# A change to a kernel

A Trainium2 kernel in raw Bass. Each change is traced through the code before it is run; then its result is given, and at the end why.

## The inputs

The reference program's inputs, by name, type and shape:

~~~text
x: float32 [3125, 160]
src: int32 [103125]
dst: int32 [103125]
edge_attr_4: float32 [103125, 4]
edge_attr_64: float32 [103125, 64]
node_vec1: float32 [3125, 1]
L0_gnn_lin1_ws: float32 [64, 64]
L0_gnn_lin1_wv: float32 [32, 32]
L0_gnn_fc_w1: float32 [64, 64]
L0_gnn_fc_w2: float32 [64, 224]
L0_gnn_sc_ws: float32 [64, 96]
L0_gnn_sc_wv: float32 [32, 32]
L0_gnn_lin2_ws: float32 [96, 96]
L0_gnn_lin2_wv: float32 [128, 32]
L1_gnn_W1: float32 [64, 64]
L1_gnn_W2: float32 [32, 64]
L1_gnn_W3: float32 [64, 32]
L1_gnn_W4: float32 [32, 32]
L1_gnn_W5: float32 [32, 32]
L1_gnn_Ws: float32 [64, 64]
L1_gnn_Wv: float32 [32, 32]
~~~

## The kernel

This version passes the check below. Parts that the changes do not touch are left out, as marked.

~~~python
import numpy as np
from contextlib import ExitStack
import concourse.bass as bass
from concourse import mybir
F32 = mybir.dt.float32
I32 = mybir.dt.int32
ALU = mybir.AluOpType
ACT = mybir.ActivationFunctionType
AXX = mybir.AxisListType.X
RMAX = bass.bass_isa.ReduceOp.max
P = 128
N = 3125
E = 103125
NT = -(-N // P)
NPAD = NT * P
S_CH, V_CH = 64, 32
VC = 3 * V_CH
D = S_CH + VC
W_N = 2 * S_CH + 3 * V_CH
S_OUT = 96
PRE = S_OUT + VC
TILES = 7
CHUNKS = ((0, 4), (4, 7))
GROUP = TILES * P
UNROLL = 4
GROUPS = -(-E // GROUP)
ITERS = GROUPS // UNROLL
# ... lines 28 to 30 left out
SHORT = tuple(tuple(u == UNROLL - 1 and REAL <= a for a, b in CHUNKS) for u in range(UNROLL))
# ... lines 32 to 35 left out
WIN = 32
# ... lines 37 to 43 left out
PLANES = tuple(n // WIN for n in SUM_N)
S_ALL, V_ALL = S_OUT + S_CH, 2 * VC
assert S_OUT == VC
ROWS = (S_OUT, D // 2)
# ... lines 48 to 50 left out
ROOTS = (0, 18, NT)
BY_ACT = 12
PIECES = ((0, 2), (BY_ACT, 15), (2, 5), (15, 18), (5, 8), (18, 22), (8, BY_ACT), (22, NT))
THIRD = 3
PICKED = ((2,), (0, 2))
MORE_AT = ((), (0,1,2))
PICK_ROWS = ((2,), (0, 1, 2))
PERIOD = 3
# ... lines 59 to 71 stand in the diff
          fc1, fc2, big0, big0_scale, l1_pair, l1_pair_scale, l1_out, l1_out_scale, out):
    table = [nc.dram_tensor(f"node_table_{l}", (NPAD, D), F32, kind="Internal").ap() for l in range(2)]
    first_rows = nc.dram_tensor("first_rows", (P, RAW * D), F32, kind="Internal").ap()
    x_v = x.rearrange("(n p) c -> p n c", p=P)
    out_v = out.rearrange("(n p) c -> p n c", p=P)
    table_v = [t.rearrange("(n p) c -> p n c", p=P) for t in table]
    ctx = ExitStack()
    with ctx:
# ... lines 80 to 83 left out
        def sem(name):
            return ctx.enter_context(nc.semaphore(name))
        acc0_all = sb("acc0", [P, 2, ACC_W])
        acc0 = acc0_all[0:ROWS[0], :, :]
        acc1 = sb("acc1", [P, 2, ACC_W])
        acc = (acc0, acc1[0:ROWS[1], :, :])
        hT = acc1[:, :, 0:NPAD]
        X = sb("X", [P, NT, D])
        H = sb("H", [P, NT, D])
# ... lines 93 to 98 left out
        first = sb("first", [P, GROUPS])
        least = sb("least", [P, 2, GROUPS])
        both = sb("both", [P, 2, GROUPS])
# ... lines 102 to 106 left out
        zero = sb("zero", [P, 1])
        pool_sb = sb("pool_sb", [P, 2])
        eps_col = sb("eps_col", [P, 1])
        warm = sb("warm", [P, 1])
        ident_sb = sb("ident_sb", [P, P])
        iota_sb = sb("iota_sb", [P, WIN])
# ... lines 113 to 115 left out
        lin = sb("lin", [P, S_ALL + V_ALL])
        lin_k = sb("lin_k", [P, S_ALL + V_ALL])
        raw_stats = sb("raw_stats", [P, RAW, 6])
        raw_var = sb("raw_var", [P, RAW, 2])
        raw_k = sb("raw_k", [P, RAW])
# ... lines 121 to 126 left out
        big0_sb = sb("big0_sb", [P, PLANES[0], PRE])
# ... lines 128 to 144 left out
        raw = prod[:, 1, :, :].rearrange("p t c -> p (t c)")[:, 0:RAW * (D + 1)].rearrange("p (t c) -> p t c", c=D + 1)
        rawT = work[:, 0:2 * HID].rearrange("p (s c n) -> p s c n", c=2, n=P)
        blank = prod[:, 0, :, :].rearrange("p t c -> p (t c)")[:, 0:HID]
        big0_k = prod[:, 0, :, :].rearrange("p t c -> p (t c)")[:, 0:PLANES[0] * PRE].rearrange("p (m c) -> p m c", c=PRE)
# ... lines 149 to 151 left out
        sums = ps("sums", [P, 2, 512])
        mixed = ps("mixed", [P, 512])
        hot = mixed[:, 0:TILES * WIN].rearrange("p (t n) -> p t n", n=WIN)
        steps = mixed[:, TILES * WIN:(TILES + 1) * WIN]
        wanted = mixed[:, 512 - P:512]
        BANKS = 4
        CHUNK_N = [slice(c, min(c + 512, NPAD)) for c in range(0, NPAD, 512)]
        batches = [range(b, b + BATCH) for b in range(0, NT, BATCH)]
        x_in = [sem(f"x_in{b}") for b in range(len(batches))]
        dst_in = sem("dst_in")
        lin_in = sem("lin_in")
        a_in = sem("a_in")
        src_in = sem("src_in")
        src_seen = sem("src_seen")
# ... lines 166 to 172 stand in the diff
        raw_ready = sem("raw_ready")
        raw_turned = sem("raw_turned")
        rawT_ready = sem("rawT_ready")
        raw_done = sem("raw_done")
        first_ready = sem("first_ready")
        first_out = sem("first_out")
        first_landed = sem("first_landed")
        first_back = sem("first_back")
        edges_in = sem("edges_in")
        iota_in = sem("iota_in")
# ... lines 183 to 185 left out
        big0_in = sem("big0_in")
# ... lines 187 to 196 left out
        h0_ready = sem("h0_ready")
        hT_turned = sem("hT_turned")
        hT_ready = sem("hT_ready")
        lin_done = sem("lin_done")
# ... lines 201 to 212 stand in the diff
        pool_seen = sem("pool_seen")
        acc1_clear = sem("acc1_clear")
        node0_done = sem("node0_done")
        sig_ready = sem("sig_ready")
# ... lines 217 to 240 left out
        def load_named(sp, layer, it):
            n = len(PICK_ROWS[layer])
            sp.dma_start(named[:, 0:n, :].rearrange("p u e -> p (u e)"),
                         (src_rows0, src_rows1)[layer][bass.ds(it, 1), :].to_broadcast([P, n * P])).then_inc(named_in[layer], 16)
        def spread(dve, tiles, n, stats_done, var_done):
            for t in tiles:
                last = nc.vector.bn_stats(stats[:, t, :], X[:, t, :])
            last.then_inc(stats_done, 1)
            dve.wait_ge(stats_done, n + 1)
            for t in tiles:
                last = nc.vector.bn_aggr(mean_var[:, t, :], stats[:, t, :])
            last.then_inc(var_done, 1)
        def root(act, tiles, n, var_done, root_done):
            at = slice(tiles[0], tiles[-1] + 1)
            act.wait_ge(var_done, n + 1)
            nc.scalar.activation(rstd[:, at], mean_var[:, at, 1], ACT.Sqrt, bias=eps_col[:, 0:1]).then_inc(root_done, 1)
        def invert(dve, tiles, n, root_done, half_done, ready):
# ... lines 258 to 261 left out
            nc.vector.scalar_tensor_tensor(out=shift[:, at], in0=mean_var[:, at, 0], scalar=-1.0, in1=rstd[:, at],
                                           op0=ALU.mult, op1=ALU.mult).then_inc(ready, 1)
        def normalise(t, ready):
            nc.scalar.activation(H[:, t, :], X[:, t, :], ACT.Relu, scale=rstd[:, t:t + 1], bias=shift[:, t:t + 1]).then_inc(ready, 1)
        class Steps:
            def __init__(self, dve, done):
                self.dve, self.done, self.n = dve, done, 0
            def __call__(self, ins):
                self.n += 1
                ins.then_inc(self.done, 1)
                self.dve.wait_ge(self.done, self.n)
        def sync_head(sp):
            for b, tiles in enumerate(batches):
                sp.dma_start(X[:, tiles[0]:tiles[-1] + 1, :], x_v[:, tiles[0]:tiles[-1] + 1, :]).then_inc(x_in[b], 16)
                if b == 2:
                    sp.dma_start(dst[:], dst_idx).then_inc(dst_in, 16)
            sp.dma_start(src[:, RAW:], src_idx[:, RAW:]).then_inc(src_in, 16)
            sp.dma_start(fc1_sb[:], fc1).then_inc(edges_in, 16)
            sp.dma_start(fc2_sb[:], fc2).then_inc(edges_in, 16)
            load_feat(sp, 0, 0)
# ... lines 282 to 320 stand in the diff
            act.dma_start(lin[:], lin_sc).then_inc(lin_in, 16)
            act.dma_start(lin_k[:], lin_sc_scale).then_inc(lin_in, 16)
            act.dma_start(a_col[:], node_vec).then_inc(a_in, 16)
            act.dma_start(src[:, 0:RAW], src_idx[:, 0:RAW]).then_inc(src_first, 16)
            act.dma_start(iota_sb[:], iota).then_inc(iota_in, 16)
            act.wait_ge(zero_set, 1)
            nc.scalar.activation(warm[:], zero[:], ACT.Sqrt)
            root(act, batches[0], 0, var_step, root_done)
            for t in range(NT):
# ... lines 330 to 333 left out
                if t in ROOT_AT:
                    n = 1 + ROOT_AT.index(t)
# ... lines 336 to 339 left out
        def turn_out(act, t):
            act.wait_ge(hT_turned, t + 1)
            nc.scalar.activation(hT[:, :, t * P:(t + 1) * P], sums[:, t % 2, 0:2 * P].rearrange("p (c n) -> p c n", c=2),
                                 ACT.Copy).then_inc(hT_ready, 1)
        def vector_head(dve):
            then = Steps(dve, setup_step)
            by_group = dst[:].rearrange("p (g t) -> p g t", t=TILES)
            def rows(tiles):
                for t in tiles:
                    dve.wait_ge(lin_done, t + 1)
                    nc.vector.tensor_scalar(H[:, t, :], banks[:, t % BANKS, 0:D], a_col[:, t:t + 1], None,
                                            ALU.mult).then_inc(rows_ready, 1)
# ... lines 352 to 357 left out
            nc.vector.memset(zero[:], 0.0).then_inc(zero_set, 1)
            spread_batch(0)
            dve.wait_ge(lin_in, 48)
            nc.vector.tensor_tensor(lin[:], lin[:], lin_k[:], ALU.mult).then_inc(lin_ready, 1)
# ... lines 362 to 364 left out
            rows(range(0, 1))
            invert_batch(1)
            rows(range(1, 2))
            spread_batch(2)
            rows(range(2, 4))
# ... lines 370 to 372 left out
            then(nc.vector.tensor_reduce(least[:, 0, :], by_group, AXX, ALU.min))
            nc.vector.tensor_scalar(least[:, 0, :], least[:, 0, :], -1.0, None, ALU.mult).then_inc(least_ready, 1)
            rows(range(4, 7))
            spread_batch(3)
            rows(range(7, 9))
            invert_batch(3)
            rows(range(9, 12))
# ... lines 380 to 399 stand in the diff
                                         dst[:].rearrange("p (g t) -> p g t", t=TILES),
                                         first[:].unsqueeze(2).to_broadcast(wide), ALU.subtract))
# ... lines 402 to 411 stand in the diff
            last.then_inc(raw_step, 1)
            dve.wait_ge(raw_step, 2)
# ... lines 414 to 458 stand in the diff
                    if t >= 2:
                        pe.wait_ge(rawT_ready, t - 1)
                    nc.tensor.transpose(sums[:, t % 2, 0:P], raw[:, t, 0:P], ident_sb[:])
                    nc.tensor.transpose(sums[:, t % 2, P:2 * P], raw[:, t, D - P:D], ident_sb[:]).then_inc(raw_turned, 1)
                if t >= 1:
                    u = t - 1
                    pe.wait_ge(rawT_ready, u + 1)
                    if u >= BANKS:
                        pe.wait_ge(first_ready, u - BANKS + 1)
                    for c, (of, cols) in enumerate(((slice(S_OUT, S_ALL), slice(0, S_CH)),
                                                    (slice(S_ALL, S_ALL + VC), slice(S_CH, D)))):
# ... lines 470 to 475 stand in the diff
        def tensor_head(pe):
            pe.wait_ge(blank_set, 1)
            for i in range(5):
                last = nc.tensor.matmul(hid_ps[:], blank[:, 0:P], blank, start=True, stop=True)
            last.then_inc(blank_used, 1)
            pe.wait_ge(lin_ready, 1)
            for t in range(NT + 1):
                if t < NT:
# ... lines 484 to 486 left out
                    nc.tensor.transpose(sums[:, t % 2, 0:P], H[:, t, 0:P], ident_sb[:])
                    nc.tensor.transpose(sums[:, t % 2, P:2 * P], H[:, t, D - P:D], ident_sb[:]).then_inc(hT_turned, 1)
                if t >= 1:
# ... lines 490 to 493 left out
                    for c, (of, cols) in enumerate(((slice(S_OUT, S_ALL), slice(0, S_CH)),
                                                    (slice(S_ALL, S_ALL + VC), slice(S_CH, D)))):
                        last = nc.tensor.matmul(banks[:, u % BANKS, cols], hT[:, c, u * P:(u + 1) * P], lin[:, of],
                                                start=True, stop=True)
                    last.then_inc(lin_done, 1)
            pe.wait_ge(rows_ready, NT)
        class Layer:
            pass
        def edge_layer(layer):
            L = f"l{layer}_"
            own_weights = layer == 0
# ... lines 505 to 512 left out
            prod_done = sem(L + "prod_done")
# ... lines 514 to 524 left out
            match_done = sem(L + "match_done")
# ... lines 526 to 528 left out
            more_at, pick_rows = MORE_AT[layer], PICK_ROWS[layer]
            def picks_of(p):
                return pick_rows if p in more_at else PICKED[layer]
            def picks_before(f, p, e):
                n = len(more_at)
                return len(PICKED[layer]) * f + (n * e + (n if p < 0 else sum(m < p for m in more_at)) if n else 0)
# ... lines 535 to 537 left out
                return picks_before(f, p, e) + i
            def pick_after(o, s, p, ahead):
                u, nxt = (o + ahead) % UNROLL, (o + ahead) // UNROLL
                then = picks_of((p + 1) % PERIOD if nxt and p >= -1 else p)
                if not own_weights and u in then and (s is None or s + ahead < GROUPS):
# ... lines 543 to 549 stand in the diff
            def passes(eng):
                total = eng.value_load(turns_i[0:1, 2:3], min_val=1, max_val=-(-N // WIN))
                return eng.Fori(0, total)
            def pass_over(eng, r):
                end = eng.snap(GROUPS * r + GROUPS)
                eng.wait_ge(acc_done, end)
                eng.sem_inc(pass_left, 1)
            def stages(eng, r, stage, last):
                pass_of[eng] = r
                q = eng.snap(ITERS * r)
                e = eng.snap(PERIODS * r + 0) - 1
                for it in range(LEAD):
                    f = eng.snap(q + it)
                    for o in range(UNROLL):
                        stage(f, it, o, UNROLL * it + o, it - LEAD, e, -1)
                with eng.Fori(0, PERIODS - 1) as k:
                    e = eng.snap(PERIODS * r + k)
# ... lines 567 to 584 left out
            def load_by_row(eng, i, k):
                eng.dma_start(by_row[i][:], src_by_row[bass.ds((PERIODS + 1) * i + k, 1), :]).then_inc(by_row_in[layer][i], 16)
            def fetch_rows(eng, which, i, a, b):
                to = slot(i, UNROLL - 1, TILES - 1)
                for c in range(a, b, AT_ONCE):
# ... lines 590 to 592 left out
                    for k, node in zip(range(c, d), nodes):
                        eng.dma_start(g[k:k + 1, to, :], table[layer][bass.ds(node, 1), :]).then_inc(row_landed[i], 16)
            def begin_rows(eng, i, f, e, again):
                if again:
                    eng.wait_ge(prod_done if own_weights else agg_done, eng.snap((2 if own_weights else 1) * UNROLL * f))
                eng.wait_ge(by_row_in[layer][i], eng.snap(16 * e + 16))
                eng.sem_inc(pass_left, 1)
            def sync(sp):
                if not own_weights:
                    load_named(sp, layer, 0)
                load_by_row(sp, 0, 0)
                with passes(sp) as r:
                    q = sp.snap(ITERS * r)
                    sp.wait_ge((rows_out, rows1_out)[layer], 16 * (len(HEAD_PIECES), len(pieces))[layer])
                    sp.sem_inc(pass_left, 1)
                    e = sp.snap(PERIODS * r)
                    for part in range(PERIOD):
                        sync_turn(sp, sp.snap(q + part), part, part, e, 0)
                    with sp.Fori(1, PERIODS) as k:
                        e = sp.snap(PERIODS * r + k)
                        for part in range(PERIOD):
                            it = sp.snap(PERIOD * k + part)
                            sync_turn(sp, sp.snap(q + it), it, part, e, k)
                    for it in range(PERIOD * PERIODS, ITERS):
# ... lines 617 to 630 stand in the diff
                    rows_end(sp, 0, r)
            def rows_end(eng, i, r):
                eng.wait_ge(by_row_in[layer][i], eng.snap(16 * PERIODS * r + 16 * (PERIODS + 1)))
                eng.sem_inc(pass_left, 1)
# ... lines 635 to 658 left out
            def wait_gathered(eng, f, it, u, h):
                ours = 16 * (CHUNKS[h][1] - CHUNKS[h][0])
                brought = own_weights and u * TILES + CHUNKS[h][1] <= RAW
                if brought and isinstance(it, int) and it == 0:
                    eng.wait_ge(first_ready, u * TILES + CHUNKS[h][1])
                    eng.wait_ge(first_back, eng.snap(pass_of[eng] + 1))
                    return
                turns = eng.snap((ITERS - 1) * pass_of[eng] + it) if SHORT[u][h] or brought else f
                eng.wait_ge(gathered[u][h], ours * turns + (0 if brought else ours))
            def gpsimd(pool):
                def gather(f, it, u):
# ... lines 670 to 672 left out
                    if own_weights and it == 1 and u == 0:
                        pool.wait_ge(first_out, 16)
                    if it:
                        used = pool.snap((2 if own_weights else 1) * (UNROLL * f + (u + 1 - UNROLL)))
                        pool.wait_ge(prod_done if own_weights else agg_done, used)
                        pool.sem_inc(gather_begun, 1)
                    p = (it - LEAD) % PERIOD if it >= LEAD else -1
                    tiles = min(tiles_of(UNROLL * it + u), TILES - fetched(p, UNROLL * it + u, u) - by_row_at(p, u, TILES - 1))
                    ends = [min(b, tiles) for a, b in CHUNKS]
                    for j in range(skip, tiles):
# ... lines 683 to 685 left out
                        nc.gpsimd.indirect_dma_start(
                            out=g[:, slot(p, u, j), :], out_offset=None, in_=table[layer],
                            in_offset=bass.IndirectOffsetOnAxis(ap=src[:, at:at + 1], axis=0),
                        ).then_inc(gathered[u][h], 16 + 16 * missing)
                with passes(pool) as r:
                    q = pool.snap(ITERS * r)
                    pool.wait_ge((rows_out, rows1_out)[layer], 16 * (len(HEAD_PIECES), len(pieces))[layer])
                    pool.sem_inc(gather_begun, 1)
                    for it in range(ITERS):
                        f = pool.snap(q + it)
# ... lines 696 to 702 stand in the diff
                    pass_over(pool, r)
            def scalar(act):
                def silu(f, o, s):
                    act.wait_ge(hid_done, UNROLL * f + (o + 1))
                    if s is None or s >= 2:
                        act.wait_ge(w_done, 2 * UNROLL * f + (2 * o - 2))
                    nc.scalar.activation(hid[:, o % 2, :], hid_ps[:], ACT.Silu,
                                         scale=float(S_CH) ** -0.5).then_inc(silu_done, 1)
                def copy(f, end):
                    act.wait_ge(lin2_done, f + end)
                    nc.scalar.activation(lin_out, lin_ps, ACT.Copy).then_inc(lin2_copied, 1)
                def put(f, p, e, u, i, nxt, first):
                    act.wait_ge(found, pick_number(f, p, e, i, nxt) + 1)
                    if not first:
                        free = UNROLL * nxt + u + 1 - UNROLL
                        if own_weights:
                            act.wait_ge(prod_done, 2 * UNROLL * f + 2 * free)
                        else:
                            act.wait_ge(agg_done, UNROLL * f + free)
                    nc.scalar.activation(g[:, slot(-1, u, TILES - 1), :], found_at[:, i, 0:D], ACT.Copy).then_inc(found_copied, 1)
# ... lines 723 to 735 left out
                def stage(f, it, o, s, p, e, k):
                    if own_weights:
                        if s == GROUPS - 1:
                            nc.scalar.activation(acc[1][:, 1, :], zero[0:ROWS[1], :].to_broadcast([ROWS[1], ACC_W]),
                                                 ACT.Copy).then_inc(acc1_clear, 1)
                        if o == 1:
                            if fetched(p, s, 2):
                                put(f, p, e, 2, 0, 0, s == 1)
                            else:
                                act.sem_inc(found_copied, 1)
# ... lines 746 to 764 left out
            def vector(dve):
# ... lines 766 to 780 left out
                def compare(f, p, e, u, i, nxt, fresh):
                    m = pick_number(f, p, e, i, nxt)
                    if i == 0:
                        dve.wait_ge(named_in[layer], 16 * f + (16 * nxt + 16))
                    if i or not fresh:
                        dve.wait_ge(match_done, m)
                    nc.vector.tensor_copy(wanted, named[:, pick_rows.index(u), :]).then_inc(named_read, 1)
                    dve.wait_ge(named_read, m + 1)
                    if not fresh:
                        dve.wait_ge(found, m if own_weights else m - 1)
                    wide = [P, NT, P]
                    nc.vector.tensor_tensor(match[layer][i], wanted.unsqueeze(1).to_broadcast(wide),
                                            node_id_sb[:].unsqueeze(2).to_broadcast(wide),
                                            ALU.is_equal).then_inc(match_done, 1)
                def products(f, it, o, h, s, p, e):
# ... lines 796 to 798 left out
                    if h and fetched(p, s, u):
                        dve.wait_ge(found_copied, pick_number(f, p, e, picks_of(p).index(u)) + 1)
# ... lines 801 to 807 left out
                    rows = g[:, at[0]:at[-1] + 1:at[1] - at[0] if n > 1 else 1, :]
# ... lines 809 to 828 left out
                    scalars(AT_W2, 1).then_inc(prod_done, 1 if tiles_of(s) == TILES else 2)
                def turn(f, o, s):
# ... lines 831 to 833 left out
                    nc.vector.transpose(turned_all[:, o % UNROLL, 0:planes, :].rearrange("p c n -> p (c n)"),
                                        sums[:, o % 2, 0:width]).then_inc(turn_done, 1)
                def accumulate(f, it, some, end):
                    at = it if end else it - 1
                    bases = [dve.value_load(place_i[0:1, bass.ds(UNROLL * at + o, 1)], min_val=0, max_val=NPAD) for o in some]
                    for o, base in zip(some, bases):
                        if o == 0:
                            dve.wait_ge(lin2_copied, f + end)
                        else:
                            dve.wait_ge(acc_done, UNROLL * f + (o if end else o - UNROLL))
                        to = acc[layer][:, :, bass.ds(base, WIN)]
                        nc.vector.tensor_tensor(to, to, lin_out[:, :, o * WIN:(o + 1) * WIN], ALU.add).then_inc(acc_done, 1)
# ... lines 846 to 852 stand in the diff
                            compare(f, p, e, (o + 2) % UNROLL, *pick_after(o, s, p, 2), s is not None and s + 2 < UNROLL)
                        if s == GROUPS - 2:
                            accumulate(f, it, range(UNROLL), 0)
                        if own_weights:
# ... lines 857 to 859 left out
                            if o == UNROLL - 1 and s != GROUPS - 1:
                                if s == GROUPS - 1 - UNROLL:
                                    dve.wait_ge(named_in[layer], 16 * f + 32)
                                    dve.sem_inc(named_read, 1)
                                    dve.sem_inc(match_done, 1)
                                else:
                                    compare(f, p, e, 2, 0, 1, False)
                    if s is None or 1 <= s <= GROUPS:
                        turn(f, o - 1, None if s is None else s - 1)
                    if s == GROUPS:
# ... lines 870 to 882 left out
            def tensor(pe):
# ... lines 884 to 891 left out
                def edge_weights(f, o, h, s):
                    if h == 0:
                        pe.wait_ge(silu_done, UNROLL * f + (o + 1))
                    if s is None or s >= 1:
                        pe.wait_ge(prod_done, 2 * UNROLL * f + (2 * o + h - 1))
                    a, b = CHUNKS[h]
                    for j in range(2):
                        for part, k in ((TOP, 0), (LOW, 1)):
                            if 2 * h + j < len(part) and part[2 * h + j] < tiles_of(s):
                                at = slice(k * S_CH, (k + 1) * S_CH)
                                last = nc.tensor.matmul(w_ps[:, h, part[2 * h + j] - a, 0:W_N],
                                                        hid[at, o % 2, (2 * h + j) * P:(2 * h + j + 1) * P], fc2_sb[at, :],
                                                        tile_position=(k * S_CH, 0), start=True, stop=True)
                    last.then_inc(w_done, 1 if tiles_of(s) == TILES else 2)
                def aggregate(f, it, o, s, p, e):
# ... lines 907 to 914 left out
                    for j in range(n):
# ... lines 916 to 924 left out
                        if own_weights:
                            for k in range(4):
# ... lines 927 to 930 left out
                                last = nc.tensor.matmul(sums[at, o % 2, 0:width].rearrange("p (m n) -> p m n", n=WIN),
                                                        sel[:, o % 2, j, at], row,
                                                        tile_position=(0, k * WIN), **first_last)
                        else:
                            last = nc.tensor.matmul(sums[:, o % 2, 0:D], sel[:, o % 2, j, :],
                                                    g[:, slot(p, o % UNROLL, j), :], **first_last)
                    last.then_inc(agg_done, 1)
                def find(f, p, e, i, nxt, first=False):
# ... lines 939 to 941 left out
                    for t in range(NT):
                        last = nc.tensor.matmul(found_at[:, i, 0:D], match[layer][i][:, t, :], H[:, t, :],
                                                start=(t == 0), stop=(t == NT - 1))
                    last.then_inc(found, 1)
                def lin2(f, end):
                    pe.wait_ge(turn_done, UNROLL * f + UNROLL * end)
                    for r in range(2):
                        of = PLANES_OF[layer][r]
                        for m in of:
                            last = nc.tensor.matmul(lin_ps[:, r, :].rearrange("p (u n) -> p u n", n=WIN),
# ... lines 952 to 990 left out
        def tensor_mid(pe):
            for t in range(NT):
                if t >= BANKS:
                    pe.wait_ge(val_ready, t - BANKS + 1)
                for r in range(2):
                    last = nc.tensor.transpose(banks[:, t % BANKS, r * S_OUT:(r + 1) * S_OUT], acc0[:, r, t * P:(t + 1) * P],
# ... lines 997 to 1000 left out
            for m in range(PLANES[1]):
                if m >= BANKS:
                    pe.wait_ge(comp_copied, m - BANKS + 1)
                for c in range(2):
                    last = nc.tensor.matmul(banks[:, m % BANKS, 0:D], pair[:, 2 * m + c, :], wout[:, c, :],
# ... lines 1006 to 1027 left out
        def vector_mid(dve):
            n = 0
            for t in range(NT + 2):
# ... lines 1031 to 1045 left out
                if u >= 0:
                    dve.wait_ge(x_ready, u + 1)
                    last = nc.vector.bn_stats(stats[:, u, :], X[:, u, :])
                    if u == parts[n][-1]:
                        last.then_inc(stats1_step, 1)
                        dve.wait_ge(stats1_step, n + 1)
                        for v in parts[n]:
                            last = nc.vector.bn_aggr(mean_var[:, v, :], stats[:, v, :])
# ... lines 1054 to 1056 left out
            for i, own in enumerate(by_dve):
# ... lines 1058 to 1061 left out
                for u in own:
                    last = nc.vector.tensor_scalar(H[:, u, :], X[:, u, :], rstd[:, u:u + 1], shift[:, u:u + 1], ALU.mult, ALU.add)
# ... lines 1064 to 1072 left out
            then = Steps(dve, edge_set)
# ... lines 1074 to 1076 left out
            nc.vector.tensor_tensor(wout[:], wout[:], wout_k[:], ALU.mult).then_inc(weights_ready, 1)
# ... lines 1078 to 1082 left out
        def sync_mid(sp):
            for tiles in pieces:
                at = slice(tiles[0], tiles[-1] + 1)
                if tiles[0] < BY_ACT:
                    sp.wait_ge(h1_ready, tiles[-1] + 1)
                else:
                    sp.wait_ge(h1_by_dve, by_dve.index(tiles) + 1)
                sp.dma_start(table_v[1][:, at, :], H[:, at, :]).then_inc(rows1_out, 16)
        def tensor_tail(pe):
            for b, tiles in enumerate(thirds):
                if b >= BANKS:
                    pe.wait_ge(y_ready, b - BANKS + 1)
                for t in tiles:
                    for r in range(2):
                        c = (t - tiles[0]) * D + r * ROWS[1]
                        last = nc.tensor.transpose(banks[:, b % BANKS, c:c + ROWS[1]], acc[1][:, r, t * P:(t + 1) * P],
                                                   ident_sb[0:ROWS[1], 0:ROWS[1]])
                last.then_inc(node1_done, 1)
# ... lines 1101 to 1115 left out
        with nc.Block() as block:
# ... lines 1117 to 1125 left out
            def _(pool):
                gpsimd_head(pool)
                pool.wait_ge(src_in, 16)
                pool.sem_inc(src_seen, 1)
# ... lines 1130 to 1137 left out
                scalar_mid(act)
                second_layer.scalar(act)
                store(act, 1)
            @block.vector
# ... lines 1142 to 1148 stand in the diff
                vector_tail(dve)
            @block.tensor
            def _(pe):
                tensor_head(pe)
# ... lines 1153 to 1157 left out
def _layer0_planes(ws, wv, sign):
# ... lines 1159 to 1161 left out
    scalars = slice(0, S_OUT)
# ... lines 1163 to 1200 left out
    to = np.zeros((P, S_ALL + V_ALL), np.float32)
# ... lines 1202 to 1287 left out
~~~

## The check

Each version is built for the chip and then run in the instruction-level simulator with its race detector on. The run must end, and the outputs must be finite and agree with the reference within bounds. A version can fail by a data race, a semaphore race, a deadlock, NaN or inf, wrong values, a read of memory that it has not written, or a refusal by the build. The simulator fills memory that was never written with NaN and refuses most reads of bytes that still belong to an earlier tile.

## Change 1, to the kernel above

~~~diff
--- before.py
+++ after.py
@@ -59,13 +59,15 @@
 LEAD = ITERS % PERIOD
 PERIODS = ITERS // PERIOD
 assert LEAD == PERIOD - 1
-ROW_TILES = (1, 2)
+ROW_TILES = (2, 2)
 PARTS = (48, 48, 32)
-SHARES = ((0, 12, 12, 12) + (12,) * 4 + (12, 12, 12, 8), (12,) * 8 + (12, 12, 8, 0))
-AT_ONCE = 8
+SHARES = ((12,) * 8 + (12, 12, 8, 0),) * 2
+AT_ONCE = 12
 assert all(sum(n) == P for n in (PARTS, *SHARES))
 RAW = TILES + CHUNKS[0][1]
 RAW_SLOTS = 4
+RAW_SOON = 8
+RAW_SETS = ((0, 4), (4, 8), (8, RAW))
 HEAD_PIECES = ((0, 5), (5, 10), (10, 15), (15, 20), (20, 23), (23, NT))
 LOAD_CHECK = "a transfer with a computed address is checked against the table's end"
 def build(nc, x, node_vec, x_node, src_idx, src_rows0, src_rows1, src_by_row, node_id, dst_idx, edge_sh, edge_feat, ident, iota, lin_sc, lin_sc_scale,
@@ -166,7 +168,7 @@
         src_first = sem("src_first")
         blank_set = sem("blank_set")
         blank_used = sem("blank_used")
-        raw_in = sem("raw_in")
+        raw_in = [sem(f"raw_in{h}") for h in range(len(RAW_SETS))]
         raw_step = sem("raw_step")
         raw_root = sem("raw_root")
         raw_scaled = sem("raw_scaled")
@@ -201,12 +203,13 @@
         rows_ready = sem("rows_ready")
         rows_out = sem("rows_out")
         setup_step = sem("setup_step")
+        place_step = sem("place_step")
         least_ready = sem("least_ready")
         both_ready = sem("both_ready")
         turns_set = sem("turns_set")
         big0_ready = sem("big0_ready")
         sc_done = [sem(f"sc_done{r}") for r in range(2)]
-        sc_ready = sem("sc_ready")
+        sc_ready = [sem(f"sc_ready{r}") for r in range(2)]
         edge_set = sem("edge_set")
         pad_clear = sem("pad_clear")
         pool_set = sem("pool_set")
@@ -282,39 +285,39 @@
             sp.dma_start(sh[:], edge_sh).then_inc(edges_in, 16)
             sp.dma_start(node_id_sb[:], node_id).then_inc(node_id_in, 16)
             load_named(sp, 0, 0)
+            sp.wait_ge(blank_used, 1)
+            sp.dma_start(big0_sb[:], big0).then_inc(big0_in, 16)
+            sp.dma_start(big0_k, big0_scale).then_inc(big0_in, 16)
             for a, b in HEAD_PIECES:
                 sp.wait_ge(rows_ready, b)
                 sp.dma_start(table_v[0][:, a:b, :], H[:, a:b, :]).then_inc(rows_out, 16)
-            sp.wait_ge(blank_used, 1)
-            sp.dma_start(big0_sb[:], big0).then_inc(big0_in, 16)
-            sp.dma_start(big0_k, big0_scale).then_inc(big0_in, 16)
             load_feat(sp, 1, 1)
+            sp.wait_ge(first_ready, RAW)
+            sp.dma_start(first_rows, g[:, 0:RAW, :].rearrange("p t c -> p (t c)")).then_inc(first_out, 16)
             sp.dma_start(pair[:], l1_pair).then_inc(pair_in, 16)
             sp.dma_start(pair_k[:], l1_pair_scale).then_inc(pair_in, 16)
             sp.dma_start(wout[:], l1_out).then_inc(pair_in, 16)
             sp.dma_start(wout_k[:], l1_out_scale).then_inc(pair_in, 16)
-            sp.wait_ge(first_ready, RAW)
-            sp.dma_start(first_rows, g[:, 0:RAW, :].rearrange("p t c -> p (t c)")).then_inc(first_out, 16)
             sp.sem_inc(first_back, 1)
             sp.wait_ge(turns_set, 1)
         def gpsimd_head(pool):
-            def raw_rows(tiles):
-                for i in tiles:
+            def raw_rows(h):
+                for i in range(*RAW_SETS[h]):
                     nc.gpsimd.indirect_dma_start(
                         out=raw[:, i, :], out_offset=None, in_=x_node,
                         in_offset=bass.IndirectOffsetOnAxis(ap=src[:, i:i + 1], axis=0),
-                    ).then_inc(raw_in, 16)
+                    ).then_inc(raw_in[h], 16)
             nc.gpsimd.memset(blank, 0.0).then_inc(blank_set, 1)
             nc.gpsimd.memset(acc0[:, :, NPAD:ACC_W], 0.0).then_inc(pad_clear, 1)
             nc.gpsimd.memset(pool_sb[:], 0.0).then_inc(pool_set, 1)
             pool.wait_ge(pool_set, 1)
             pool.wait_ge(src_first, 16)
             pool.wait_ge(x_in[-1], 16)
-            raw_rows(range(0, 6))
+            for h in range(len(RAW_SETS)):
+                raw_rows(h)
             pool.wait_ge(least_ready, 1)
             nc.gpsimd.partition_all_reduce(both[:].rearrange("p a g -> p (a g)"),
                                            least[:].rearrange("p a g -> p (a g)"), P, RMAX).then_inc(both_ready, 1)
-            raw_rows(range(6, RAW))
             pool.wait_ge(turns_set, 1)
         def scalar_head(act):
             act.dma_start(ident_sb[:], ident).then_inc(lin_in, 16)
@@ -380,20 +383,29 @@
             spread_batch(4)
             rows(range(12, 13))
             invert_batch(4)
-            rows(range(13, 20))
-            dve.wait_ge(both_ready, 1)
+            for t in range(13, NT):
+                rows(range(t, t + 1))
+                if t == 22:
+                    turns(then)
+                if 15 <= t < 15 + RAW_SOON:
+                    raw_spread(dve, t - 15)
+            for i in range(RAW_SOON, RAW):
+                raw_spread(dve, i)
+        def turns(then):
+            then.dve.wait_ge(both_ready, 1)
             then(nc.vector.tensor_tensor(span[:], both[0:1, 0, :], both[0:1, 1, :], ALU.add))
             then(nc.vector.tensor_reduce(turns_f[:], span[:], AXX, ALU.max))
             then(nc.vector.tensor_copy(turns_i[:, 0:1], turns_f[:]))
             then(nc.vector.tensor_scalar(turns_i[:, 1:2], turns_i[:, 0:1], WIN.bit_length() - 1, None,
                                          ALU.arith_shift_right))
             nc.vector.tensor_scalar(turns_i[:, 2:3], turns_i[:, 1:2], 1.0, None, ALU.add).then_inc(turns_set, 1)
-            rows(range(20, NT))
-            then(nc.vector.tensor_scalar(first[:], both[:, 0, :], -1.0, None, ALU.mult))
-            windows(then)
-            dve.wait_ge(iota_in, 16)
-            then(nc.vector.tensor_copy(steps, iota_sb[:]))
-            dve.wait_ge(turns_set, 1)
+        def raw_spread(dve, i):
+            for a, b in RAW_SETS:
+                if i == a:
+                    dve.wait_ge(raw_in[RAW_SETS.index((a, b))], 16 * (b - a))
+            last = nc.vector.bn_stats(raw_stats[:, i, :], raw[:, i, 0:D])
+            if i == RAW - 1:
+                last.then_inc(raw_step, 1)
         def windows(then):
             wide = [P, GROUPS, TILES]
             then(nc.vector.tensor_tensor(rel[:].rearrange("p (g t) -> p g t", t=TILES),
@@ -402,10 +414,7 @@
             then(nc.vector.tensor_copy(place[:], first[0:1, :]))
             then(nc.vector.tensor_copy(place_i[:], place[:]))
         def vector_raw(dve):
-            dve.wait_ge(raw_in, 16 * RAW)
-            for i in range(RAW):
-                last = nc.vector.bn_stats(raw_stats[:, i, :], raw[:, i, 0:D])
-            last.then_inc(raw_step, 1)
+            then = Steps(dve, place_step)
             dve.wait_ge(raw_step, 1)
             for i in range(RAW):
                 last = nc.vector.bn_aggr(raw_var[:, i, :], raw_stats[:, i, :])
@@ -414,45 +423,46 @@
             for i in range(RAW):
                 nc.vector.tensor_scalar(raw[:, i, 0:D], raw[:, i, 0:D], raw_var[:, i, 0:1], 0.0,
                                         ALU.subtract, ALU.max).then_inc(raw_ready, 1)
-        def vector_first(dve):
             dve.wait_ge(raw_root, 1)
             nc.vector.reciprocal(raw_k[:], raw_k[:]).then_inc(raw_scaled, 1)
             dve.wait_ge(raw_scaled, 1)
             nc.vector.tensor_tensor(raw_k[:], raw_k[:], raw[:, :, D], ALU.mult).then_inc(raw_scaled, 1)
-            dve.wait_ge(big0_in, 32)
-            nc.vector.tensor_tensor(big0_sb[:], big0_sb[:], big0_k, ALU.mult).then_inc(big0_ready, 1)
             dve.wait_ge(raw_scaled, 2)
             for i in range(RAW):
                 dve.wait_ge(raw_done, i + 1)
                 nc.vector.tensor_scalar(g[:, i, :], banks[:, i % BANKS, 0:D], raw_k[:, i:i + 1], None,
                                         ALU.mult).then_inc(first_ready, 1)
-            dve.wait_ge(sc_ready, 2 * len(CHUNK_N))
+                if i == 3:
+                    then(nc.vector.tensor_scalar(first[:], both[:, 0, :], -1.0, None, ALU.mult))
+                    windows(then)
+                if i == 7:
+                    dve.wait_ge(iota_in, 16)
+                    then(nc.vector.tensor_copy(steps, iota_sb[:]))
+        def vector_self(dve):
+            for j, at in enumerate(CHUNK_N):
+                dve.wait_ge(sc_done[1], j + 1)
+                nc.vector.tensor_copy(acc0[:, 1, at], sums[0:S_OUT, 1, 0:at.stop - at.start]).then_inc(sc_ready[1], 1)
+            dve.wait_ge(big0_in, 32)
+            nc.vector.tensor_tensor(big0_sb[:], big0_sb[:], big0_k, ALU.mult).then_inc(big0_ready, 1)
+            dve.wait_ge(sc_ready[0], len(CHUNK_N))
             dve.wait_ge(pad_clear, 1)
             dve.wait_ge(edges_in, 48)
+            dve.wait_ge(turns_set, 1)
         def scalar_self(act):
-            for j, at in enumerate(CHUNK_N):
-                for r in range(2):
-                    act.wait_ge(sc_done[r], j + 1)
-                    nc.scalar.activation(acc0[:, r, at], sums[0:S_OUT, r, 0:at.stop - at.start], ACT.Copy).then_inc(sc_ready, 1)
-                if j == 4:
-                    act.wait_ge(raw_step, 2)
-                    nc.scalar.activation(raw_k[:], raw_var[:, :, 1], ACT.Sqrt, bias=eps_col[:, 0:1]).then_inc(raw_root, 1)
-            nc.scalar.activation(warm[:], zero[:], ACT.Silu)
+            act.wait_ge(raw_step, 2)
+            nc.scalar.activation(raw_k[:], raw_var[:, :, 1], ACT.Sqrt, bias=eps_col[:, 0:1]).then_inc(raw_root, 1)
             for i in range(RAW):
                 act.wait_ge(raw_turned, i + 1)
                 if i >= RAW_SLOTS:
                     act.wait_ge(raw_done, i - RAW_SLOTS + 1)
                 nc.scalar.activation(rawT[:, i % RAW_SLOTS, :, :], sums[:, i % 2, 0:2 * P].rearrange("p (c n) -> p c n", c=2),
                                      ACT.Copy).then_inc(rawT_ready, 1)
+            for j, at in enumerate(CHUNK_N):
+                act.wait_ge(sc_done[0], j + 1)
+                nc.scalar.activation(acc0[:, 0, at], sums[0:S_OUT, 0, 0:at.stop - at.start], ACT.Copy).then_inc(sc_ready[0], 1)
+            nc.scalar.activation(warm[:], zero[:], ACT.Silu)
             act.wait_ge(turns_set, 1)
         def tensor_self(pe):
-            for j, at in enumerate(CHUNK_N):
-                for r, cols in enumerate((slice(0, S_OUT), slice(S_ALL + VC, S_ALL + V_ALL))):
-                    if j:
-                        pe.wait_ge(sc_ready, 2 * (j - 1) + r + 1)
-                    nc.tensor.matmul(sums[0:S_OUT, r, 0:at.stop - at.start], lin[:, cols], hT[:, r, at],
-                                     start=True, stop=True).then_inc(sc_done[r], 1)
-            pe.wait_ge(sc_ready, 2 * len(CHUNK_N))
             for t in range(RAW + 1):
                 if t < RAW:
                     pe.wait_ge(raw_ready, t + 1)
@@ -470,6 +480,14 @@
                         last = nc.tensor.matmul(banks[:, u % BANKS, cols], rawT[:, u % RAW_SLOTS, c, :], lin[:, of],
                                                 start=True, stop=True)
                     last.then_inc(raw_done, 1)
+            for j, at in enumerate(CHUNK_N):
+                for r, cols in enumerate((slice(0, S_OUT), slice(S_ALL + VC, S_ALL + V_ALL))):
+                    if j:
+                        pe.wait_ge(sc_ready[r], j)
+                    nc.tensor.matmul(sums[0:S_OUT, r, 0:at.stop - at.start], lin[:, cols], hT[:, r, at],
+                                     start=True, stop=True).then_inc(sc_done[r], 1)
+            for r in range(2):
+                pe.wait_ge(sc_ready[r], len(CHUNK_N))
             pe.wait_ge(turns_set, 1)
             pe.wait_ge(first_ready, RAW)
             pe.wait_ge(edges_in, 48)
@@ -543,7 +561,7 @@
                     return then.index(u), nxt
                 return None
             def fetched(p, s, u):
-                return u in picks_of(p) and not (own_weights and s is not None and s >= GROUPS - UNROLL)
+                return u in picks_of(p) and not (own_weights and s is not None and not UNROLL <= s < GROUPS - UNROLL)
             found_at = sums[:, 0:1, 256:512] if own_weights else banks
             def tiles_of(s):
                 return REAL if s == GROUPS - 1 else TILES
@@ -617,14 +635,16 @@
                         f = sp.snap(q + it)
                         more_rows(sp, f, it, it - (ITERS - PERIOD), sp.snap(PERIODS * r + (PERIODS - 1)))
                         if it == ITERS - 1:
+                            if own_weights:
+                                sp.wait_ge(prod_done, sp.snap(2 * UNROLL * f + 3))
+                                sp.dma_start(g[:, 0:RAW, :].rearrange("p t c -> p (t c)"), first_rows).then_inc(first_landed, 16)
+                                sp.wait_ge(first_landed, sp.snap(16 * r + 16))
+                                sp.sem_inc(first_back, 1)
                             pass_over(sp, r)
                         for h in range(HALVES):
                             more_feat(sp, f, it, h)
                     end = sp.snap(16 * f + 32)
                     if own_weights:
-                        sp.dma_start(g[:, 0:RAW, :].rearrange("p t c -> p (t c)"), first_rows).then_inc(first_landed, 16)
-                        sp.wait_ge(first_landed, sp.snap(16 * r + 16))
-                        sp.sem_inc(first_back, 1)
                         for h in range(HALVES):
                             sp.wait_ge(feat_in[h], end)
                     sp.wait_ge(named_in[layer], end)
@@ -696,7 +716,8 @@
                         for u in range(UNROLL):
                             gather(f, it, u)
                     if own_weights:
-                        pool.wait_ge(raw_in, 16 * RAW)
+                        for h, (a, b) in enumerate(RAW_SETS):
+                            pool.wait_ge(raw_in[h], 16 * (b - a))
                         nc.gpsimd.tensor_tensor(pool_sb[:, 1:2], pool_sb[:, 0:1], pool_sb[:, 0:1], ALU.add).then_inc(pool_set, 1)
                         pool.wait_ge(pool_set, pool.snap(r + 2))
                         pool.sem_inc(pool_seen, 1)
@@ -846,7 +867,12 @@
                 def stage(f, it, o, s, p, e, k):
                     if s == 0:
                         dve.wait_ge(node_id_in, 16)
-                        compare(f, p, e, PICKED[layer][0], 0, 0, True)
+                        if own_weights:
+                            dve.wait_ge(named_in[layer], 16 * f + 16)
+                            dve.sem_inc(named_read, 1)
+                            dve.sem_inc(match_done, 1)
+                        else:
+                            compare(f, p, e, PICKED[layer][0], 0, 0, True)
                     if s is None or s < GROUPS:
                         select(f, it, o, s)
                         if pick_after(o, s, p, 2):
@@ -1142,7 +1168,7 @@
             def _(dve):
                 vector_head(dve)
                 vector_raw(dve)
-                vector_first(dve)
+                vector_self(dve)
                 first_layer.vector(dve)
                 vector_mid(dve)
                 second_layer.vector(dve)
~~~

### Trace

1. The diff, hunk by hunk.
 - Constants: `ROW_TILES` becomes (2, 2), layer 0's `SHARES` becomes layer 1's, and `AT_ONCE` goes 8→12. `RAW_SOON` and `RAW_SETS` are new.
 - Semaphores: `raw_in` becomes a list of 3 and `sc_ready` a list of 2. `place_step` is new.
 - `sync_head`: the `big0` loads move before the table stores, and the `first_rows` store before the `pair` loads.
 - `gpsimd_head`: all 11 raw gathers are issued before the all-reduce.
 - `vector_head`: `turns` runs at t=22, with `raw_spread` spread over t=15..22 and after.
 - `vector_raw` takes over the `first` rows, `windows` and `steps`. `vector_self` copies `sums` bank 1 to `acc0[:, 1]`.
 - `scalar_self` and `tensor_self`: raw work first, self terms after.
 - `fetched`: false for s < 4 in layer 0.
 - `sync`: the return copy into `g` moves before `pass_over`.
 - `gpsimd`: waits on three `raw_in`.
 - DVE `stage` at s == 0: layer 0 increments instead of comparing.
 - Block: `vector_first` becomes `vector_self`.

2. Constants. 8·12+12+12+8+0 = 128, so the assertion holds for both layers. RAW = 7+4 = 11, so `RAW_SETS` is (0,4), (4,8), (8,11). `ROW_TILES[0]` = 2 gives layer 0 a second row-fetched tile. Its loops, slots and scalar-side calls are in lines left out, as is the register load of `fetch_rows` at 12 nodes. Layer 1 already runs with `ROW_TILES` 2 and the same shares. That shows the index ranges exist, but not that layer 0's waits suit a second fetcher. This stays open.

3. Head of SP. Can the early `big0_k` load land on `blank` while PE reads it? `sp.wait_ge(blank_used, 1)` precedes it, and that is incremented by the last matmul reading `blank`; matmuls complete in order. `blank_used` depends only on `blank_set`, so SP cannot stall the table stores for ever. `wait_ge(first_ready, RAW)` now precedes the `pair` loads. `first_ready` comes from DVE and PE work that needs none of those weights, so no cycle appears.

4. Pool head and the raw statistics. Pool issues 11 gathers, then waits `least_ready`, which DVE sets before `rows(range(4, 7))`. DVE at t=15 waits `raw_in[0]` ≥ 64, at t=19 `raw_in[1]` ≥ 64, and for i=8 `raw_in[2]` ≥ 48. Each total is the full count of its set, so no partial completion satisfies it. At t=22 `turns` waits `both_ready`, which needs only `least_ready` and Pool's earlier waits. `raw_spread` 0..7 falls on t=15..22 and the later loop takes 8..10; i=10 increments `raw_step`. All 11 statistics are written before `bn_aggr`.

5. `vector_raw`, Act and PE on raw rows. Act first waits `raw_step` 2, set by DVE without needing anything from `scalar_self`. It writes `raw_k`, then copies turned rows. PE's trip t=0 writes `sums` bank 0. Its last user was Act's `hT` copy. PE ends the head with `rows_ready` ≥ NT, which needs the matmuls on every `hT` tile, so those copies are done and `banks` is read out. t=2 waits `rawT_ready` 1; u=4 waits `first_ready` 1. DVE's i=0 waits `raw_done` 1, having waited `raw_root`. The last trip, t=11, waits `rawT_ready` 11. No circular wait: each waits on an earlier step of its own row or on an earlier row.

6. `first`, `windows` and `steps` at i=3 and i=7. `both` was waited for in `turns`, earlier on the same engine. Each printed operation goes through `then`, whose counter starts at 0 on the fresh `place_step`. `dst` is read earlier in the head. `steps` is a VectorE fp32 write into `mixed`, a legal PSUM write.

7. Self terms. The j=0 matmuls write both `sums` banks without a wait. Are the turned raw rows still there? `rawT_ready` ≥ 11 was met in the last raw trip, so both banks are read. For j ≥ 1, `pe.wait_ge(sc_ready[r], j)` orders the overwrite after copy j-1. There are 7 chunks: 3200 = 6·512 + 128. DVE reads bank 1 and Act bank 0, so there is no collision; the Trainium skill treats different banks as safe. DVE does not wait for its own `sc_ready[1]`, yet it later accumulates into `acc0[:, 1]`. PE waits `sc_ready[1]` ≥ 7 before the edge layer, and `accumulate` waits `lin2_copied`, which descends from PE. That closes the read-after-write.

8. `big0_k` lies in `prod[:, 0]`. Its read now comes after all `first_ready` increments, so PE's `first_ready` wait no longer covers it. Could layer 0's first product overwrite it during that read? Both are VectorE instructions. The Trainium skill describes a VectorE pipeline flush before the next instruction, and its warning concerns reads after writes. An overwrite after a read starts behind the finished stream. A wait on `big0_ready` by PE ahead of layer 0's first edge weights would also order it; no such wait is in the printed lines. Slight suspicion remains over how the detector treats it.

9. Picks in the first turn. GROUPS = 116 and ITERS = 29. At s=0 DVE increments `named_read` and `match_done` to 1 after `named_in`. At s=1 Act finds `fetched(-2, 1, 2)` false and increments `found_copied`. The products of s=2 skip the wait, and Pool now gathers all 7 tiles for it=0, u=2. At s=3 `compare` has m=1: it waits `match_done` 1, `named_read` 2 and `found` 1. The `found` increment must come from PE without a real find. PE's calls are left out. The final-turn skip at s=111 already needs PE to handle a false `fetched`, but whether the first call uses the same test cannot be seen. A call that ignored it would read a `match` that no `compare` has filled. Open.

10. Does the extra gather of slot (−1, 2, 6) collide with the next `put`? At s=5, f=1 and `free` = 0+2+1−4 = −1, so Act waits `prod_done` ≥ 8−2 = 6: groups 0, 1 and 2 done. The row is read before it is replaced.

11. Return copy. At it=28 SP waits `prod_done` ≥ 8f+3: both halves of group 0 and the first half of group 1, which are 7+4 = 11 tiles. In natural slot order those are exactly `g[:, 0:RAW]`. `slot` is left out for p=2, so that ordering is inferred from the constants. Is the DRAM source complete? Pool waits `first_out` before its it=1 gather, whose rows feed later `prod_done` increments, so the store has landed. `first_landed` is waited for in full before `first_back`. SP then waits `acc_done`; nothing DVE or PE needs in the last turn comes from SP after that copy, as `more_feat` follows `pass_over` as before.

12. `first_back` now rises before the pass ends. A waiter for r+1 passed it at it=0, and the rise to r+2 is ordered behind that pass's products, so no wait is met by a wrong increment.

13. Weighing. Every printed chain closes. The riskiest new access is the early overwrite of `g[:, 0:RAW]`, closed by `sp.wait_ge(prod_done, sp.snap(2 * UNROLL * f + 3))`. What remains is unprinted: PE's first `find` (a `match` that no `compare` has filled), layer 0's second row fetcher, and the same-engine overwrite of `big0_k`. None is shown to fail, so the forecast is a pass with moderate confidence.

Verdict before the run: it passes the check (chance of passing: 63 in 100).

### Result

The version passed the check. It also gave the right result on a Trainium2 chip.

## Why change 1 passed

A near version failed with a semaphore race:

~~~text
SemaphoreRace: DVE (I-14678) waits for semaphore $113 raw_in >= 16, which can be met by Pool (I-4215) (incremented it to 16) and also by Pool (I-4245) (incremented it to 176): on hardware the wait may pass after either.
~~~

From that version to this one:

~~~diff
--- before.py
+++ after.py
@@ -68,4 +68,5 @@
 RAW_SLOTS = 4
 RAW_SOON = 8
+RAW_SETS = ((0, 4), (4, 8), (8, RAW))
 HEAD_PIECES = ((0, 5), (5, 10), (10, 15), (15, 20), (20, 23), (23, NT))
 LOAD_CHECK = "a transfer with a computed address is checked against the table's end"
@@ -168,5 +169,5 @@
         blank_set = sem("blank_set")
         blank_used = sem("blank_used")
-        raw_in = sem("raw_in")
+        raw_in = [sem(f"raw_in{h}") for h in range(len(RAW_SETS))]
         raw_step = sem("raw_step")
         raw_root = sem("raw_root")
@@ -301,10 +302,10 @@
             sp.wait_ge(turns_set, 1)
         def gpsimd_head(pool):
-            def raw_rows(tiles):
-                for i in tiles:
+            def raw_rows(h):
+                for i in range(*RAW_SETS[h]):
                     nc.gpsimd.indirect_dma_start(
                         out=raw[:, i, :], out_offset=None, in_=x_node,
                         in_offset=bass.IndirectOffsetOnAxis(ap=src[:, i:i + 1], axis=0),
-                    ).then_inc(raw_in, 16)
+                    ).then_inc(raw_in[h], 16)
             nc.gpsimd.memset(blank, 0.0).then_inc(blank_set, 1)
             nc.gpsimd.memset(acc0[:, :, NPAD:ACC_W], 0.0).then_inc(pad_clear, 1)
@@ -313,5 +314,6 @@
             pool.wait_ge(src_first, 16)
             pool.wait_ge(x_in[-1], 16)
-            raw_rows(range(RAW))
+            for h in range(len(RAW_SETS)):
+                raw_rows(h)
             pool.wait_ge(least_ready, 1)
             nc.gpsimd.partition_all_reduce(both[:].rearrange("p a g -> p (a g)"),
@@ -399,5 +401,7 @@
             nc.vector.tensor_scalar(turns_i[:, 2:3], turns_i[:, 1:2], 1.0, None, ALU.add).then_inc(turns_set, 1)
         def raw_spread(dve, i):
-            dve.wait_ge(raw_in, 16 * (i + 1))
+            for a, b in RAW_SETS:
+                if i == a:
+                    dve.wait_ge(raw_in[RAW_SETS.index((a, b))], 16 * (b - a))
             last = nc.vector.bn_stats(raw_stats[:, i, :], raw[:, i, 0:D])
             if i == RAW - 1:
@@ -713,5 +717,6 @@
                             gather(f, it, u)
                     if own_weights:
-                        pool.wait_ge(raw_in, 16 * RAW)
+                        for h, (a, b) in enumerate(RAW_SETS):
+                            pool.wait_ge(raw_in[h], 16 * (b - a))
                         nc.gpsimd.tensor_tensor(pool_sb[:, 1:2], pool_sb[:, 0:1], pool_sb[:, 0:1], ALU.add).then_inc(pool_set, 1)
                         pool.wait_ge(pool_set, pool.snap(r + 2))
~~~

The easiest place to break is DVE reading `raw` while later Pool gathers are still in flight. Pool issues all 11 gathers without waiting between them, and `raw_spread` may now start before the last has landed.

The protecting line is `dve.wait_ge(raw_in[RAW_SETS.index((a, b))], 16 * (b - a))`. The sets hold 4, 4 and 3 gathers, so DVE waits for 64, 64 and 48. Each value is the whole count of its own semaphore, so only the landing of every gather in that set can meet it.

The near version used one `raw_in` and `dve.wait_ge(raw_in, 16 * (i + 1))`. The message says the wait for 16 can be met by Pool (I-4215), which brought it to 16, and by Pool (I-4245), which brought it to 176 = 16 · 11.

The deciding rule is in the Trainium skill's DMA page: transfers in flight on one semaphore can fill each other's count, as each of 16 engines posts +1 separately, so row 0 may be missing at 16. The message agrees. The kernel before the change also shared one `raw_in`, but DVE waited for `16 * RAW`, the full 176. A chip run of the near version: not run. The passing version ran correctly on the chip.

The trace in hindsight. The forecast was right. Step 4 decided it: 64, 64 and 48 are full counts, "so no partial completion satisfies it". The last step nevertheless named the `first_rows` copy as riskiest.

Step 8 is false in "An overwrite after a read starts behind the finished stream": the VectorE page says a next instruction that is not held starts earlier.

Steps 2, 9 and 11 rested on left-out lines (the second row fetcher, `by_row_at` and PE's `find` calls, `slot`). The pass settles those, and the `big0_k` overwrite, for this check only; the correct chip run shows no more than that run.

To carry over. When a change lets a reader start on the first of several DMAs still in flight, check that each wait asks for the full count of its semaphore, or that every increment it does not count is ordered after the wait or after the increments it counts; otherwise give each set that is waited for separately its own semaphore.
